# A change to a kernel

A Trainium2 kernel in raw Bass. Each change is traced through the code before it is run; then its result is given, and at the end why.

## The inputs

The reference program's inputs, by name, type and shape:

~~~text
x: float32 [128, 64, 128]
ctx_1024: float32 [128, 64, 128]
L0_attn_Wq: float32 [128, 1024]
L0_attn_bq: float32 [1024]
L0_attn_Wk: float32 [128, 1024]
L0_attn_bk: float32 [1024]
L0_attn_Wv: float32 [128, 1024]
L0_attn_bv: float32 [1024]
L0_attn_Wproj: float32 [1024, 128]
L0_attn_bproj: float32 [128]
L0_attn_wq_feat: float32 [64, 32]
L0_attn_wk_feat: float32 [64, 32]
L0_xattn_Wq: float32 [128, 128]
L0_xattn_bq: float32 [128]
L0_xattn_Wk: float32 [128, 128]
L0_xattn_bk: float32 [128]
L0_xattn_Wv: float32 [128, 128]
L0_xattn_bv: float32 [128]
L0_xattn_Wo: float32 [128, 128]
L0_xattn_bo: float32 [128]
L0_ffn_W_fc: float32 [512, 128]
L0_ffn_ln_w: float32 [512]
L0_ffn_ln_b: float32 [512]
L0_ffn_W_proj: float32 [128, 512]
~~~

## The kernel

This version passes the check below. Parts that the changes do not touch are left out, as marked.

~~~python
import numpy as np
import concourse.bass as bass
from concourse import mybir
from contextlib import ExitStack
NB = 128
T = 64
D = 128
NG = 16
H = 16
SMALL1 = (0, 64, 128, 136, 144, 176)
SMALL2 = (0, 128, 132, 260, 388, 516, 644, 772, 773, 774, 778, 781, 785, 913)
class Passed:
    def __init__(self, e):
        self.e, self.value = e, {}
    def wait_ge(self, sem, value):
# ... lines 16 to 23 stand in the diff
q3@0 gam biasA g4+@0 g5@0 split@1 xb@0 loadc@0 g6@0 g7@0 c0+@0 dT@0 c1+@0 loadx@1 loadx@2 c2+@0 c3@0 xw c4@0 c5+@0 c6@0 c7+@0 bias2 bc0@0 csplit@0
bias3 sbar
"""
PERIOD = """
k0 k1 down0@4 down1@4 k2 score0@2 split@-1 loadc score1@2 o0@1 o1@1 rows@2 st1@1 g0+ g1+ g2+ g3 ap2@3 down2@4 k3 down3@4 ab2@3 q0 prob0@2 prob1@2 st3@4
ap1@1 ap3@4 c0+ c1 pv0@2 x1s@1 ab1@1 ks gs0@3 c2 gs1@3 pv1@2 stat@3 up0@3 up1@3 up2@3 up3@3 q1 gh0@3 oturn0@2 cs0@2 kst q2 cs1@2 oturn1@2 q3 g4 g5 g6
# ... lines 30 to 44 stand in the diff
    on_act, word = word.endswith("+"), word.rstrip("+")
    name = word if word in WHOLE else word.rstrip("0123456789")
    return name, int(word[len(name):] or 0), int(lag or 0), on_act
def plan():
    at = []
    for name, t, n, on_act in map(step, HEAD.split()):
        at.append((name, n, t, on_act))
    for n in range(1, NG - 1):
        for name, t, lag, on_act in map(step, PERIOD.split()):
            if 0 <= n - lag < NG:
                at.append((name, n - lag, t, on_act))
    for name, t, n, on_act in map(step, TAIL.split()):
        at.append((name, NG - n, t, on_act))
    return at
def decoder_kernel(nc, a, out):
# ... lines 60 to 62 left out
    two = range(2)
    with ExitStack() as ctx:
        def sb(name, cols, dt=F32, parts=128):
            return ctx.enter_context(nc.sbuf_tensor(name, [parts, cols], dt))
        def sem(name):
            return ctx.enter_context(nc.semaphore("s_" + name))
# ... lines 69 to 74 stand in the diff
        uses = {}
        for name, s, t, _ in PLAN:
            for i in range(WIDE.get(name, 1) if name in BANKED else 0):
                uses[name, s, WIDE.get(name, 1) * t + i] = (len(uses) % 8, len(uses) // 8 + 1)
        def filled(name, s, t=0):
            b, n = uses[name, s, t]
            return full[b], n
        def emptied(name, s, t=0):
            b, n = uses[name, s, t]
            return empty[b], n
        Qm, Kg, PT, kp = [sb(f"Qm{i}", 2048) for i in two], sb("Kg", 2048), [sb(f"PT{i}", 2048) for i in two], sb("kp", 2048)
        gall, yo = sb("gall", 2048), [sb(f"yo{i}", 512) for i in two]
        g = [gall[:, 512 * t:512 * t + 512] for t in range(4)]
        xs, xT, cxT = [sb(f"xs{i}", 512) for i in two], sb("xT", 512), sb("cxT", 512)
# ... lines 89 to 94 left out
        ident, lnw, xWq, xWk, xWv, xWo, xbv, xbq, xbk, jm, bm, hm, pick = [small2[:, SMALL2[i]:SMALL2[i + 1]] for i in range(13)]
# ... lines 96 to 100 left out
        nbeta, biasA, bias2, bias3 = sb("nbeta", 128), sb("biasA", 128), sb("bias2", 128), sb("bias3", 128)
        tfc, tpj, pick16, bqm, bkm = sb("tfc", 512, F16), sb("tpj", 512, F16), sb("pick16", 128, F16), sb("bqm", 4), sb("bkm", 4)
# ... lines 103 to 105 left out
        qT, xb = sb("qT", 2048), sb("xb", 512)
# ... lines 107 to 110 left out
        x1s, x1h = sb("x1s", 1024, F16), x1T[:, :].bitcast(F16)
        xWh, xWl = sb("xWh", 512, F16), sb("xWl", 512, F16)
        xWqh, xWkh, xWvh, xWoh = [xWh[:, 128 * i:128 * i + 128] for i in range(4)]
        xWql, xWkl, xWvl, xWol = [xWl[:, 128 * i:128 * i + 128] for i in range(4)]
        cxs = sb("cxs", 1024, F16)
        Km, Vblk = [sb(f"Km{i}", 512) for i in two], [sb(f"Vblk{i}", 2048) for i in two]
        Qu, OT = sb("Qu", 512), [sb(f"OT{i}", 512) for i in two]
        mx, Mrow, M2 = [sb(f"mx{i}", 64) for i in two], [sb(f"Mrow{i}", 128, F16, 64) for i in two], [sb(f"M2{i}", 1024, F16) for i in two]
        rs, cn, cT = [sb(f"rs{i}", 32) for i in two], [sb(f"cn{i}", 256) for i in two], [sb(f"cT{i}", 512, F16) for i in two]
        cs = [sb(f"cs{i}", 512, F16) for i in two]
        x2 = [sb(f"x2{i}", 512) for i in two]
        x2s, x2T = sb("x2s", 1024, F16), sb("x2T", 1024, F16)
# ... lines 123 to 129 stand in the diff
        s_xT, s_sel = sem("xT_loaded"), sem("sel")
        s_xs, s_cx = [sem(f"xs{i}_loaded") for i in two], sem("cxT_loaded")
        s_mrow = [sem(f"M{i}_spread") for i in two]
        s_y = [sem(f"y{i}_stored") for i in two]
        s_const, s_zero = sem("constants"), sem("zeros")
        s_hi = {k: sem(k + "_hi") for k in ("wq", "wk")}
        s_rows, s_prep = sem("prep_rows"), sem("prep_ternary")
        s_xh, s_xl = sem("xh"), sem("xl")
        s_De, s_Dv, s_Dblk, s_xb = sem("D_eps"), sem("Dv"), sem("Dblk"), sem("xb")
        s_x1b, s_x2b = sem("x1_biased"), sem("x2_biased")
        s_qm, s_rs = sem("Q_masked"), sem("rs")
        s_nr, s_ms, s_x2c = sem("mean_rstd"), sem("mean_part"), sem("x2_less_mean")
        s_ch, s_cl, s_cT = sem("c_hi"), sem("c_lo"), [sem(f"c{t}_transposed") for t in two]
        s_xwh, s_xwl = sem("xW_hi"), sem("xW_lo")
# ... lines 144 to 150 stand in the diff
        ZEROS = 6
        K4 = KSz[:, 0:1024].rearrange("p (b g c) -> p b g c", b=8, g=4)
        Kown = [KSz[:, 256 * t:256 * t + 288].rearrange("p (b g c) -> p g b c", b=2, g=4)[:, :, :, 0:4] for t in range(4)]
        qG = qT[:, :].rearrange("p (g t n) -> p t g n", g=4, t=4)
        def tile(t, w=128):
            return slice(t * w, t * w + w)
        def pe_program(e):
            w = Passed(e)
            def start(name, s, t=0):
                b, n = uses[name, s, t]
                if n > 1:
                    w.wait_ge(empty[b], n - 1)
                return bank[b], full[b]
# ... lines 164 to 178 left out
            def mh(c2):
# ... lines 180 to 186 left out
                        m = e.matmul(bank[uses["mh", 0, c][0]][:, tile(k)], WvT[r, tile(i)], Wpj[r, tile(i)], start=True, stop=True)
# ... lines 188 to 208 left out
            def gam():
# ... lines 210 to 212 left out
            def sbar():
# ... lines 214 to 218 left out
            def kexp(s, t):
# ... lines 220 to 225 left out
            def qexp(s, g_):
# ... lines 227 to 268 left out
            def gmat(s, b):
# ... lines 270 to 274 left out
            def cmat(s, b):
# ... lines 276 to 284 left out
            def outp(s, half):
# ... lines 286 to 304 left out
            def flip(s):
# ... lines 306 to 310 left out
            def kproj(s):
                bk, done = start("kproj", s)
                w.wait_ge(s_xwl, 1)
# ... lines 314 to 317 left out
            def qproj(s):
                bk, done = start("qproj", s)
                if s in flipped:
                    w.wait_ge(*emptied("flip", s))
                    e.matmul(bk[:, :], xWq[:, :], x1T[:, :], start=True, stop=True).then_inc(done, 1)
                else:
                    w.wait_ge(s_xwl, 1)
# ... lines 325 to 328 left out
            def vproj(s):
                bk, done = start("vproj", s)
                w.wait_ge(s_xwl, 1)
# ... lines 332 to 335 left out
                    m = e.matmul(bk[:, tile(t)], cxs[:, tile(4 + t)], xWvh[:, :], start=False, stop=True)
                m.then_inc(done, 1)
            def score(s, tp):
# ... lines 339 to 345 stand in the diff
                        bk, done = start("score", s, 4 * tp + j)
                        rows = slice(32 * j, 32 * j + 32)
                        for bb in two:
                            b, k = 4 * tp + 2 * bb + t2, 4 * tp + 2 * t2 + bb
                            m = e.matmul(bk[64 * bb:64 * bb + 64, tile(t2, 256)], Qu[rows, tile(b, 64)],
                                         Kg[rows, :].rearrange(by_head, g=4)[:, :, tile(k, 64)], start=True, stop=True)
                        if t2 == 1:
                            m.then_inc(done, 1)
            def rows(s):
                bk, done = start("rows", s)
                for i in range(8):
                    w.wait_ge(*emptied("score", s, i))
                e.transpose(bk[0:64, 0:128], mx[s % 2][:, :], ident[:, :]).then_inc(done, 1)
            def prob(s, tp):
                p = s % 2
# ... lines 361 to 366 stand in the diff
                    for bb in two:
                        e.matmul(bk[64 * bb:64 * bb + 64, :], pick16[32 * j:32 * j + 2, tile(bb, 64)], M2[p][32 * j:32 * j + 2, tile(tp, 512)], start=True, stop=False)
                for t2 in two:
                    for j in range(4):
                        bk, done = start("prob", s, 4 * tp + j)
                        rows = slice(32 * j, 32 * j + 32)
# ... lines 373 to 378 left out
            def pv(s, tp):
                bk, done = start("pv", s, tp)
                w.wait_ge(s_zero, ZEROS)
                w.wait_ge(*emptied("vproj", s))
                for j in range(4):
                    w.wait_ge(*emptied("prob", s, 4 * tp + j))
                for t2 in two:
                    for hh in range(H):
                        g_, j = hh // 4, hh % 4
                        c0 = 512 * j + 256 * t2 + 64 * g_
                        m = e.matmul(bk[32 * j:32 * j + 32, tile(2 * g_ + t2, 64)], V3[s % 2][:, 32 * tp + 16 * t2 + hh, :], PT[tp][:, c0:c0 + 64],
                                     start=True, stop=True)
                m.then_inc(done, 1)
            def oturn(s, tp):
                bk, done = start("oturn", s, tp)
                w.wait_ge(*emptied("pv", s, tp))
# ... lines 395 to 440 stand in the diff
                    fold("wq", WqT, fq, s_WqT)
                elif name == "wk":
                    fold("wk", WkT, fk, s_WkT)
                elif name == "wb":
                    fold_bias()
                elif name == "mh":
# ... lines 447 to 453 left out
                elif name == "gam":
                    gam()
                elif name == "bias3":
                    acc("bias3", lnb, tpr, None, 4)
                elif name == "sbar":
                    sbar()
                elif name in ("ks", "kst", "dT", "bc", "flip", "kproj", "qproj", "vproj", "rows", "flip3"):
# ... lines 461 to 467 stand in the diff
                bk = bank[uses[name, s, t][0]][0:parts, 0:cols]
                w.wait_ge(*filled(name, s, t))
                src = bk if shape is None else bk.rearrange(shape, k=4)
                e.activation(dst, src, ACT.Copy, scale=scale).then_inc(emptied(name, s, t)[0], 1)
            def hi(name, dst):
                w.wait_ge(*filled(name, 0))
                e.activation(dst[:, :], bank[uses[name, 0, 0][0]][:, :], ACT.Copy).then_inc(s_hi[name], 1)
            def mh(c2):
# ... lines 476 to 478 left out
            def nbeta_():
                w.wait_ge(*filled("nbeta", 0))
                e.activation(nb, bank[uses["nbeta", 0, 0][0]][:, 0:128], ACT.Copy)
                copy("nbeta", 0, 0, nbeta[:, :], cols=128, scale=-1e-6)
            def kexp(s, t):
# ... lines 484 to 486 left out
                e.activation(kp[:, tile(t, 512)], bank[uses["k", s, t][0]][:, :], ACT.Exp).then_inc(emptied("k", s, t)[0], 1)
            def qexp(s, g_):
                w.wait_ge(*filled("q", s, g_))
                w.wait_ge(*emptied("wb", 0))
                if s > 0:
                    w.wait_ge(*filled("o", s - 1, 3))
                e.activation(qT[:, tile(g_, 512)], bank[uses["q", s, g_][0]][:, :], ACT.Exp, bias=qb[:, g_:g_ + 1]).then_inc(emptied("q", s, g_)[0], 1)
            def ksum(s):
                if s > 0:
                    w.wait_ge(*filled("kst", s - 1))
                copy("ks", s, 0, KS[:, :])
            def gmat(s, b):
# ... lines 499 to 503 left out
            def cmat(s, b):
# ... lines 505 to 507 left out
            def xw():
                w.wait_ge(s_small2, 16)
                e.activation(xWh[:, :], xWall, ACT.Copy).then_inc(s_xwh, 1)
            def x1hi(s):
                w.wait_ge(s_ln["1"], 4 * s + 4)
                if s > 0:
                    w.wait_ge(s_x1T, 16 * s)
                e.activation(x1s[:, 0:512], x1[s % 2][:, :], ACT.Copy).then_inc(s_x1h, 1)
            def flip(s):
                if s > 0:
                    w.wait_ge(*filled("qproj", s - 1))
                copy("flip", s, 0, x1T[:, :])
            def kproj(s):
                w.wait_ge(s_const, 5)
                if s > 1:
                    w.wait_ge(*filled("prob", s - 2, 7))
                w.wait_ge(*filled("kproj", s))
                bk = bank[uses["kproj", s, 0][0]]
                e.activation(Km[s % 2][:, :], bk[:, :], ACT.Identity, bias=xbk[:, 0:1])
                if s > 0:
                    w.wait_ge(*filled("score", s - 1, 7))
                for g_ in range(4):
                    m = e.activation(Kg[:, tile(g_, 512)], bk[:, :], ACT.Identity, scale=hm[:, g_:g_ + 1], bias=bkm[:, g_:g_ + 1])
                m.then_inc(emptied("kproj", s)[0], 1)
            def qproj(s):
                p = s % 2
                w.wait_ge(s_const, 4)
                if s > 1:
                    w.wait_ge(*filled("prob", s - 2, 7))
# ... lines 537 to 543 stand in the diff
            def vproj(s):
                p = s % 2
                w.wait_ge(s_zero, ZEROS)
                if s > 1:
                    w.wait_ge(*filled("pv", s - 2, 1))
                w.wait_ge(*filled("vproj", s))
                b3 = bank[uses["vproj", s, 0][0]][:, :].rearrange("p (n c) -> p n c", c=8)
                e.activation(V3[p][0:64, :, 0:8], b3[0:64], ACT.Copy)
                e.activation(V3[p][64:128, :, 9:17], b3[64:128], ACT.Copy).then_inc(emptied("vproj", s)[0], 1)
            def rows(s):
# ... lines 554 to 556 left out
            def prob(s, tp):
                w.wait_ge(*filled("prob", s, 4 * tp))
                if s > 0:
                    w.wait_ge(*filled("pv", s - 1, tp))
                else:
                    w.wait_ge(*emptied("biasA", 0))
                    w.wait_ge(*emptied("bias2", 0))
                    w.wait_ge(*emptied("nbeta", 0))
                for j in range(4):
                    i = 4 * tp + j
                    w.wait_ge(*filled("prob", s, i))
                    e.activation(PT[tp][:, tile(j, 512)], bank[uses["prob", s, i][0]][:, :], ACT.Exp, scale=SM).then_inc(emptied("prob", s, i)[0], 1)
            def pv(s, tp):
                if s > 0:
                    w.wait_ge(*filled("oturn", s - 1, tp))
                copy("pv", s, tp, OT[tp][:, :])
            def chi(s, tp):
                w.wait_ge(*emptied("oturn", s, tp))
                if s > 0:
                    w.wait_ge(s_cT[tp], 16 * s)
                e.activation(cs[tp][:, 0:256], cn[tp][:, :], ACT.Copy).then_inc(s_ch, 1)
# ... lines 578 to 601 stand in the diff
                    w.wait_ge(s_gT[t - 2], 16 * (s + 1))
                elif s > 0:
                    w.wait_ge(s_gT[t + 2], 16 * s)
                e.activation(gs[t % 2][:, 0:512], g[t][:, :], ACT.Copy).then_inc(s_gh, 1)
            for name, s, t, on_act in PLAN:
                if name == "wq":
# ... lines 608 to 618 left out
                elif name in ("biasA", "bias2", "bias3"):
                    copy(name, 0, 0, {"biasA": biasA, "bias2": bias2, "bias3": bias3}[name][:, :], cols=128)
                elif name == "sbar":
                    for k in ("wq", "wk", "wb"):
                        w.wait_ge(*emptied(k, 0))
                    copy("sbar", 0, 0, Sneg, cols=128, scale=-1.0)
                elif name == "nbeta":
# ... lines 626 to 637 stand in the diff
                e.memset(ones[:, :], 1.0).then_inc(s_const, 1)
                e.memset(mhalf[:, :], -0.5).then_inc(s_const, 1)
                e.memset(KSz[:, :], 0.0).then_inc(s_const, 1)
            def lo(name, dst):
                w.wait_ge(s_hi[name], 1)
                e.tensor_tensor(dst[1][:, :], bank[uses[name, 0, 0][0]][:, :], dst[0][:, :], ALU.subtract).then_inc(emptied(name, 0)[0], 1)
            def xw():
                w.wait_ge(s_xwh, 1)
                w.wait_ge(s_small2, 16)
                e.tensor_tensor(xWl[:, :], xWall, xWh[:, :], ALU.subtract).then_inc(s_xwl, 1)
            def sel_():
                w.wait_ge(s_const, 1)
                w.wait_ge(s_small2, 16)
                e.tensor_scalar(sel, ones[:, :], bm[:, 2:3], None, ALU.mult).then_inc(s_sel, 1)
            def bias_cols():
                w.wait_ge(*filled("wb", 0))
                e.tensor_copy(qb[:, :], bank[uses["wb", 0, 0][0]][:, 0:4]).then_inc(emptied("wb", 0)[0], 1)
            def gam():
# ... lines 656 to 660 left out
                w.wait_ge(*filled("gam", 0))
                e.tensor_scalar(hg[:, 0:2], bk[:, 0:2], 1.0 / 65536, 1e-6, ALU.mult, ALU.add).then_inc(emptied("gam", 0)[0], 1)
                w.wait_ge(*emptied("gam", 0))
                e.tensor_scalar(hg[:, 2:4], hg[:, 0:2], -0.5, None, ALU.mult).then_inc(s_prep, 1)
                w.wait_ge(s_prep, 1)
                e.tensor_scalar(hg[:, 0:2], hg[:, 0:2], 0.5, None, ALU.mult).then_inc(s_rows, 1)
# ... lines 667 to 683 left out
                e.tensor_copy(KS[:, :], bank[uses["ks", s, 0][0]][:, :]).then_inc(emptied("ks", s)[0], 1)
            def flip(s):
# ... lines 686 to 688 left out
                e.tensor_copy(x1T[:, :], bank[uses["flip", s, 0][0]][:, :]).then_inc(emptied("flip", s)[0], 1)
            def pv(s, tp):
# ... lines 691 to 693 left out
                e.tensor_copy(OT[tp][:, :], bank[uses["pv", s, tp][0]][:, :]).then_inc(emptied("pv", s, tp)[0], 1)
# ... lines 695 to 706 left out
            def denom(s):
# ... lines 708 to 710 left out
                e.tensor_scalar(De[:, :], bank[uses["dT", s, 0][0]][:, 0:64], 1e-6, None, ALU.add).then_inc(emptied("dT", s)[0], 1)
                w.wait_ge(*emptied("dT", s))
# ... lines 713 to 715 left out
            def broadcast(s):
                for g_ in range(4):
                    w.wait_ge(*emptied("q", s, g_))
                for t in range(4):
                    w.wait_ge(*filled("bc", s, t))
                    e.tensor_tensor(qG[:, t], qG[:, t], bank[uses["bc", s, t][0]][:, :].rearrange("p (g n) -> p g n", g=4),
                                    ALU.mult).then_inc(emptied("bc", s, t)[0], 1)
            def gmat(s, b):
# ... lines 724 to 728 left out
                e.tensor_copy(GT[b % 4][:, :], bank[uses["g", s, b][0]][:, :]).then_inc(emptied("g", s, b)[0], 1)
            def cmat(s, b):
# ... lines 731 to 733 left out
                e.tensor_copy(Cb[b][:, :], bank[uses["c", s, b][0]][:, :]).then_inc(emptied("c", s, b)[0], 1)
            def outp(s, half):
                p = s % 2
                w.wait_ge(s_xb, s + 1)
                if s > 1:
                    w.wait_ge(*emptied("proj", s - 2, 1))
                for t in (2 * half, 2 * half + 1):
                    w.wait_ge(*filled("o", s, t))
# ... lines 742 to 747 stand in the diff
                if s > 0:
                    w.wait_ge(s_rstd[k], s)
                if s > 0 and k == "4":
                    w.wait_ge(s_nr, s)
                for t in range(4):
                    e.bn_aggr(mv[k][:, 2 * t:2 * t + 2], st[k][:, 6 * t:6 * t + 6]).then_inc(s_mv[k], 1)
                w.wait_ge(s_mv[k], 4 * s + 4)
            def apply(k, s, x):
                w.wait_ge(s_rstd[k], s + 1)
                for t in range(4):
                    e.tensor_scalar(x[:, tile(t)], x[:, tile(t)], mv[k][:, 2 * t:2 * t + 1], rstd[k][:, t:t + 1], ALU.subtract, ALU.mult).then_inc(s_ln[k], 1)
            def qproj(s):
# ... lines 760 to 764 left out
                m.then_inc(emptied("qproj", s)[0], 1)
            def score(s, tp):
                if s > 1:
                    w.wait_ge(*filled("rows", s - 2))
                for j in range(4):
                    i = 4 * tp + j
                    c0 = 16 * j + 8 * tp
                    w.wait_ge(*filled("score", s, i))
                    e.tensor_reduce(mx[s % 2][:, c0:c0 + 8], bank[uses["score", s, i][0]][:, :].rearrange("p (n k) -> p n k", k=64), AX.X, ALU.max).then_inc(emptied("score", s, i)[0], 1)
            def oturn(s, tp):
                n = 2 * s + tp + 1
                b3 = bank[uses["oturn", s, tp][0]][:, :].rearrange("p (m c) -> p m c", c=32)
                to = cn[tp][:, :].rearrange("p (b m c) -> p m b c", b=2, m=16)
                r3 = rs[tp][:, :].rearrange("p (m b) -> p m b", b=2)
                w.wait_ge(*filled("oturn", s, tp))
                e.reciprocal(r3, b3[:, :, 8:18:9]).then_inc(s_rs, 1)
# ... lines 781 to 784 left out
                e.tensor_tensor(to, own, r3.unsqueeze(3).to_broadcast([128, 16, 2, 8]), ALU.mult).then_inc(emptied("oturn", s, tp)[0], 1)
            def proj(s, tp):
                p = s % 2
                w.wait_ge(s_x1b, s + 1)
                if s > 1:
                    w.wait_ge(*emptied("down", s - 2, 3))
                w.wait_ge(*filled("proj", s, tp))
                e.tensor_tensor(x2[p][:, tile(tp, 256)], bank[uses["proj", s, tp][0]][:, 0:256], x1[s % 2][:, tile(tp, 256)], ALU.add).then_inc(emptied("proj", s, tp)[0], 1)
# ... lines 793 to 808 stand in the diff
                w.wait_ge(s_x2c, s + 1)
                if s > 1:
                    w.wait_ge(s_y[p], 16 * (s // 2))
# ... lines 812 to 817 stand in the diff
                    lo("wq", Wqf)
                elif name == "wk":
                    lo("wk", Wkf)
                elif name == "wb":
                    bias_cols()
                elif name == "gam":
                    gam()
                elif name == "xw":
                    xw()
                elif name == "nbeta":
# ... lines 828 to 835 stand in the diff
                    x, ready = {"st1": (x1, "o"), "st2": (x2, "proj"), "st3": (yo, "down")}[name]
                    stats(name[2], s, [x[s % 2][:, tile(i)] for i in range(4)], ready)
                elif name in ("ap1", "ap2", "ap3"):
                    apply(name[2], s, {"ap1": x1, "ap2": x2, "ap3": yo}[name][s % 2])
                elif name == "flip3":
                    flip3(s)
                elif name == "stat":
# ... lines 843 to 850 stand in the diff
                for i in two:
                    n = 3 * i
                    w.wait_ge(s_zero, n)
                    e.memset(Vblk[i][:, :], 0.0).then_inc(s_zero, 1)
# ... lines 855 to 859 left out
            def split(s):
                p = s % 2
                w.wait_ge(s_xT, 16 * (s + 1))
                if s > 1:
                    w.wait_ge(*filled("q", s - 2, 3))
                e.tensor_copy(xh[p][:, :], xT[:, :]).then_inc(s_xh, 1)
                w.wait_ge(s_xh, s + 1)
                e.tensor_tensor(xl[p][:, :], xT[:, :], xh[p][:, :], ALU.subtract).then_inc(s_xl, 1)
            def csplit(s):
                w.wait_ge(s_cx, 16 * (s + 1))
                if s > 0:
                    w.wait_ge(*filled("kproj", s - 1))
                    w.wait_ge(*filled("vproj", s - 1))
                e.tensor_copy(cxs[:, 0:512], cxT[:, :]).then_inc(s_cxh, 1)
                w.wait_ge(s_cxh, s + 1)
                e.tensor_tensor(cxs[:, 512:1024], cxT[:, :], cxs[:, 0:512], ALU.subtract).then_inc(s_cxl, 1)
# ... lines 876 to 884 left out
            def denom(s):
# ... lines 886 to 889 left out
                e.tensor_tensor(Dblk[:, :].rearrange("p (b n) -> p b n", b=2), Dv[:, :].unsqueeze(1).to_broadcast([128, 2, 64]),
                                bm[:, 0:2].unsqueeze(2).to_broadcast([128, 2, 64]), ALU.mult).then_inc(s_Dblk, 1)
            def root(k, s):
                w.wait_ge(s_mv[k], 4 * s + 4)
                e.tensor_scalar(ve[k][:, :], mv[k][:, 1::2], 1e-5, 1.0, ALU.add, ALU.mult).then_inc(s_ve[k], 1)
# ... lines 895 to 897 left out
            def st(k, s):
                if s > 0:
                    w.wait_ge(s_ln[k], 4 * s)
                root(k, s)
            def x1lo(s):
                w.wait_ge(s_ln["1"], 4 * s + 4)
                w.wait_ge(s_x1h, s + 1)
                e.tensor_tensor(x1s[:, 512:1024], x1[s % 2][:, :], x1s[:, 0:512], ALU.subtract).then_inc(s_x1l, 1)
            def ab1(s):
                w.wait_ge(s_ln["1"], 4 * s + 4)
                w.wait_ge(*emptied("bias2", 0))
                if s in flipped:
                    w.wait_ge(*filled("flip", s))
                else:
                    w.wait_ge(s_x1l, s + 1)
                addbias(x1[s % 2], x1[s % 2], bias2).then_inc(s_x1b, 1)
            def ap2(s):
                x = x2[s % 2]
                w.wait_ge(s_ln["2"], 4 * s + 4)
                if s > 0:
                    w.wait_ge(s_x2T, 16 * s)
                e.tensor_copy(x2s[:, 0:512], x[:, :]).then_inc(s_x2h, 1)
                w.wait_ge(s_x2h, s + 1)
# ... lines 921 to 927 stand in the diff
                w.wait_ge(*emptied("bias3", 0))
                addbias(x2[s % 2], x2[s % 2], bias3).then_inc(s_x2b, 1)
            def gscale(s, t):
                w.wait_ge(s_Wff, 32)
                w.wait_ge(s_st["4"], 4 * s + t + 1)
                e.tensor_tensor(g[t][:, :], g[t][:, :], lnr[:, :], ALU.mult).then_inc(s_gs, 1)
            def glo(s, t):
                w.wait_ge(s_gh, 4 * s + t + 1)
                w.wait_ge(s_gs, 4 * s + t + 1)
                e.tensor_tensor(gs[t % 2][:, 512:1024], g[t][:, :], gs[t % 2][:, 0:512], ALU.subtract).then_inc(s_gl, 1)
            def stat(s):
                if s > 0:
                    w.wait_ge(*emptied("down", s - 1, 3))
                root("4", s)
                w.wait_ge(s_rstd["4"], s + 1)
                e.tensor_tensor(nr[:, :], mv["4"][:, 0::2], rstd["4"][:, :], ALU.mult).then_inc(s_nr, 1)
                w.wait_ge(s_nr, s + 1)
                w.wait_ge(*emptied("sbar", 0))
                w.wait_ge(s_x2b, s + 1)
                w.wait_ge(s_x2T, 16 * min(s + 1, NG - len(by_pe)))
                e.tensor_tensor(ms.rearrange("p (t d) -> p t d", t=4), Sneg.unsqueeze(1).to_broadcast([128, 4, 128]),
# ... lines 949 to 954 stand in the diff
                e.tensor_tensor(cs[tp][:, 256:512], cn[tp][:, :], cs[tp][:, 0:256], ALU.subtract).then_inc(s_cl, 1)
            for name, s, t, on_act in PLAN:
                if name == "zeros":
# ... lines 958 to 963 stand in the diff
                    {"gs": gscale, "gl": glo, "cs": clo}[name](s, t)
        def sp_program(e):
            w = Passed(e)
# ... lines 967 to 984 left out
            def loadx(s):
                p = s % 2
                if s > 0:
                    w.wait_ge(s_xl, s)
                e.dma_start(xT[:, :], a["xT"][s]).then_inc(s_xT, 16)
# ... lines 990 to 993 left out
            def loadc(s):
# ... lines 995 to 997 left out
            def rows(s):
                p = s % 2
                if s > 1:
                    w.wait_ge(*filled("prob", s - 2, 7))
                w.wait_ge(*emptied("rows", s))
                for bb in two:
                    e.dma_start(M2[p][bb:128:32, :].rearrange("p (m n) -> p m n", n=64), Mrow[p][:, tile(bb, 64)]).then_inc(s_mrow[p], 16)
            def x1turn(s):
                w.wait_ge(s_x1l, s + 1)
                if s > 0:
                    w.wait_ge(*filled("qproj", s - 1))
                e.dma_start(x1h[:, :].rearrange("p (n c) -> p n c", n=8), x1s[:, :], transpose=True).then_inc(s_x1T, 16)
            def ap2(s):
                w.wait_ge(s_x2l, s + 1)
                if s > 0:
                    w.wait_ge(*filled("up", s - 1, 3))
                e.dma_start(x2T[:, :].rearrange("p (n c) -> p n c", n=8), x2s[:, :], transpose=True).then_inc(s_x2T, 16)
            def glo(s, t):
                w.wait_ge(s_gl, 4 * s + t + 1)
                if s > 0:
                    w.wait_ge(*filled("down", s - 1, t))
                e.dma_start(gT[t][:, :].rearrange("p (n c) -> p n c", n=8), gs[t % 2][:, :], transpose=True).then_inc(s_gT[t], 16)
            def cturn(s, tp):
                w.wait_ge(s_cl, 2 * s + tp + 1)
                if s > 0:
                    w.wait_ge(*filled("proj", s - 1, tp))
# ... lines 1024 to 1031 stand in the diff
                elif name in ("loadx", "loadc", "rows", "ap3") or name == "ap2" and s not in by_pe:
                    {"loadx": loadx, "loadc": loadc, "rows": rows, "ap2": ap2, "ap3": ap3}[name](s)
                elif name == "x1s":
                    x1turn(s)
                elif name == "gl":
                    glo(s, t)
# ... lines 1038 to 1044 stand in the diff
            sp_program(e)
        @block.gpsimd
        def _(e):
            pool_program(e)
        @block.scalar
        def _(e):
            act_program(e)
        @block.vector
        def _(e):
            dve_program(e)
        @block.tensor
        def _(e):
# ... lines 1057 to 1069 left out
def kernel(**inputs):
# ... lines 1071 to 1097 left out
    xb = [w[f"L0_xattn_b{k}"].reshape(4, 4, 8).transpose(1, 2, 0).reshape(128, 1) for k in "qk"]
# ... lines 1099 to 1117 left out
~~~

## The check

Each version is built for the chip and then run in the instruction-level simulator with its race detector on. The run must end, and the outputs must be finite and agree with the reference within bounds. A version can fail by a data race, a semaphore race, a deadlock, NaN or inf, wrong values, a read of memory that it has not written, or a refusal by the build. The simulator fills memory that was never written with NaN and refuses most reads of bytes that still belong to an earlier tile.

## Change 1, to the kernel above

~~~diff
--- before.py
+++ after.py
@@ -16,8 +16,8 @@
         if self.value.get(sem.name, 0) < value:
             self.e.wait_ge(sem, value)
             self.value[sem.name] = value
-WIDE = {"score": 4, "prob": 4, "mh": 2, "bc": 4, "o": 2}
-BANKED = "k q ks kst dT bc g c o flip kproj vproj qproj score rows prob pv oturn proj flip3 up turn down wq wk wb mh biasA bias2 nbeta gam bias3 sbar".split()
+WIDE = {"score": 4, "prob": 4, "mh": 2, "bc": 4, "o": 2, "flip3": 2}
+BANKED = "k q ks kst dT bc g c o flip kproj vproj qproj score rows prob pv oturn cturn proj flip3 up turn down wq wk wb mh biasA bias2 nbeta gam bias3 sbar".split()
 WHOLE = "small1 small2 x1s flip3 ab1 ab2 st1 st2 st3 ap1 ap2 ap3 bias2 bias3".split()
 HEAD = """
 wb wk wq k0@0 small1 k1@0 zeros WkT k2@0 WqT split@0 k3@0 q0@0 q1@0 ks@0 g0+@0 g1+@0 loadx@0 mh0 mh1 Wvp g2+@0 g3+@0 bv q2@0 small2 kst@0 Wff nbeta
@@ -30,15 +30,15 @@
 gs2@3 gl0@3 g7 gh1@3 qproj@1 gl1@3 kproj@1 c3 dT c4+ c5 c6 gs3@3 c7+ proj0@2 csplit proj1@2 vproj@1 xb gh2@3 st2@2 gl2@3 loadx@-2 gl3@3 gh3@3 bc0
 """
 TAIL = """
-k0@1 k1@1 score0@3 ap2@4 k2@1 ab2@4 kproj@2 xb@1 score1@3 o0@2 o1@2 st1@2 rows@3 g0+@1 gs0@4 g1@1 down0@5 down1@5 down2@5 up0@4 up1@4 ap1@2 down3@5 up2@4
-up3@4 x1s@2 k3@1 stat@4 g2@1 g3@1 prob0@3 c0@1 gh0@4 gs1@4 c1@1 loadc@1 prob1@3 c2@1 qproj@2 ks+@1 gl0@4 pv0+@3 gs2@4 gh1@4 gs3@4 gl1@4 pv1+@3 q0@1
-cs0@3 kst@1 oturn0@3 q1@1 cs1@3 oturn1@3 gl2@4 ab1@2 csplit@1 gh2@4 down0@4 score0@2 gl3@4 score1@2 gh3@4 c3+@1 vproj@2 proj0@3 q2@1 q3@1 proj1@3
+k0@1 k1@1 score0@3 ap2@4 k2@1 ab2@4 kproj@2 xb@1 score1@3 o0@2 o1@2 st1@2 rows@3 g0+@1 gs0@4 g1@1 down0@5 down1@5 down2@5 up0@4 up1@4 ap1@2 down3@5
+up2@4 up3@4 x1s@2 k3@1 stat@4 g2@1 g3@1 prob0@3 c0@1 gh0@4 gs1@4 c1@1 loadc@1 prob1@3 c2@1 qproj@2 ks+@1 gl0@4 pv0+@3 gs2@4 gh1@4 gs3@4 gl1@4 pv1+@3
+q0@1 cs0@3 kst@1 oturn0@3 q1@1 cs1@3 oturn1@3 gl2@4 ab1@2 csplit@1 gh2@4 down0@4 score0@2 gl3@4 score1@2 gh3@4 c3+@1 vproj@2 proj0@3 q2@1 q3@1 proj1@3
 st2@3 down1@4 rows@2 g4+@1 g5+@1 g6@1 ap2@3 g7+@1 c4@1 dT@1 c5@1 c6@1 down2@4 prob0@2 st3@5 bc0@1 ab2@3 c7@1 gs0@3 up0@3 down3@4 up1@3 stat@3 ap3@5
 up2@3 up3@3 kproj@1 o0@1 o1@1 st1@1 st3@4 vproj@1 pv0+@2 gs1@3 gh0@3 prob1@2 ap1@1 gs2@3 cs0@2 flip@1 oturn0@2 gl0@3 qproj@1 pv1+@2 oturn1@2 score0@1
 score1@1 down0@3 gh1@3 proj0@2 gl1@3 gl2@3 down1@3 gh2@3 cs1@2 gh3@3 gs3@3 rows@1 down2@3 proj1@2 gl3@3 prob0@1 prob1@1 st2@2 ap2@2 ap3@4 ab2@2
-down3@3 st3@3 flip3@2 pv0+@1 pv1@1 oturn0@1 up0@2 ab1@1 cs0@1 up1@2 oturn1@1 cs1@1 stat@2 ap3@3 up2@2 up3@2 proj0@1 proj1@1 st2@1 turn0@2 turn1@2
-turn2@2 ap2@1 turn3@2 flip3@1 down0@2 down1@2 down2@2 ab2@1 down3@2 st3@2 up0@1 up1@1 stat@1 up2@1 up3@1 turn0@1 turn1@1 turn2@1 turn3@1 ap3@2 down0@1
-down1@1 down2@1 down3@1 st3@1 ap3@1
+down3@3 st3@3 tw@1 flip3@2 pv0+@1 pv1@1 oturn0@1 up0@2 ab1@1 cturn0@1 up1@2 oturn1@1 cturn1@1 stat@2 ap3@3 up2@2 up3@2 proj0@1 proj1@1 st2@1 turn0@2
+turn1@2 turn2@2 ap2@1 turn3@2 flip3@1 down0@2 down1@2 down2@2 ab2@1 down3@2 st3@2 up0@1 up1@1 stat@1 up2@1 up3@1 turn0@1 turn1@1 turn2@1 turn3@1 ap3@2
+down0@1 down1@1 down2@1 down3@1 st3@1 ap3@1
 """
 def step(word):
     word, _, lag = word.partition("@")
@@ -69,6 +69,7 @@
         PLAN = plan()
         flipped = {s for name, s, t, _ in PLAN if name == "flip"}
         by_pe = sorted({s for name, s, t, _ in PLAN if name == "turn"})
+        cross_by_pe = {s for name, s, t, _ in PLAN if name == "cturn"}
         bank = [ctx.enter_context(nc.psum_tensor(f"bank{i}", [128, 512], F32)) for i in range(8)]
         full = [sem(f"bank{i}_full") for i in range(8)]
         empty = [sem(f"bank{i}_empty") for i in range(8)]
@@ -123,7 +124,7 @@
         ms = x2s[:, :].bitcast(F32)
         gs, gTs, lnr = [sb(f"gs{i}", 1024, F16) for i in two], sb("gT", 4096, F16), sb("lnr", 512)
         gT = [gTs[:, 1024 * t:1024 * t + 1024] for t in range(4)]
-        gTc = [gTs[:, :].rearrange("p (t h c n) -> p t h c n", t=4, h=2, c=4)[:, :, :, c, :] for c in range(4)]
+        gT32, cT32, tpw = [v.bitcast(F32) for v in gT], [v[:, :].bitcast(F32) for v in cT], xT
         st, mv, ve, rstd = [{k: sb(n + k, c) for k in "1234"} for n, c in (("st", 24), ("mv", 8), ("ve", 4), ("rstd", 4))]
         V3 = [v[:, :].rearrange("p (n c) -> p n c", c=32) for v in Vblk]
         s_small1, s_WkT, s_WqT, s_Wvp, s_small2, s_Wff, s_bv = [sem(n + "_loaded") for n in ("small1", "WkT", "WqT", "Wvp", "small2", "Wff", "bv")]
@@ -144,7 +145,7 @@
         s_cxh, s_cxl = sem("ctx_hi"), sem("ctx_lo")
         s_x1h, s_x1l, s_x1T = sem("x1_hi"), sem("x1_lo"), sem("x1_transposed")
         s_x2h, s_x2l, s_x2T = sem("x2_hi"), sem("x2_lo"), sem("x2_transposed")
-        s_x2hp, s_ghp = sem("x2_hi_by_pe"), sem("gT_hi_by_pe")
+        s_x2hp, s_tpw, s_qu = sem("x2_hi_by_pe"), sem("W_proj_scaled"), sem("Q_unmasked")
         s_gs, s_gh, s_gl, s_gT = sem("g_scaled"), sem("g_hi"), sem("g_lo"), [sem(f"g{t}_transposed") for t in range(4)]
         by_head = "p (g n) -> p g n"
         s_st, s_mv, s_ve, s_rstd, s_ln = [{k: sem(f"ln{k}_{n}") for k in "1234"} for n in ("stats", "mean", "var_eps", "rstd", "done")]
@@ -339,7 +340,7 @@
                 p = s % 2
                 for j in range(4):
                     bk, done = start("score", s, 4 * tp + j)
-                w.wait_ge(*emptied("qproj", s))
+                w.wait_ge(s_qu, s + 1)
                 w.wait_ge(*emptied("kproj", s))
                 for t2 in two:
                     for j in range(4):
@@ -361,6 +362,7 @@
                 for j in range(4):
                     bk, done = start("prob", s, 4 * tp + j)
                 w.wait_ge(s_prep, 6)
+                w.wait_ge(*emptied("qproj", s))
                 w.wait_ge(s_mrow[p], 32 * (s // 2 + 1))
                 for j in range(4):
                     bk, done = start("prob", s, 4 * tp + j)
@@ -395,46 +397,60 @@
                 for k in range(4):
                     m = e.transpose(bk[:, tile(k)], OT[tp][:, tile(k)], ident[:, :])
                 m.then_inc(done, 1)
+            def cturn(s, tp):
+                bk, done = start("cturn", s, tp)
+                w.wait_ge(*emptied("oturn", s, tp))
+                for bb in two:
+                    m = e.transpose(bk[:, tile(bb)], cn[tp][:, tile(bb)], ident[:, :])
+                m.then_inc(done, 1)
             def proj(s, tp):
                 bk, done = start("proj", s, tp)
-                w.wait_ge(s_xwl, 1)
-                w.wait_ge(s_cT[tp], 16 * (s + 1))
-                for bb in two:
-                    e.matmul(bk[:, tile(bb)], cT[tp][:, tile(bb)], xWoh[:, :], start=True, stop=False)
-                    e.matmul(bk[:, tile(bb)], cT[tp][:, tile(2 + bb)], xWoh[:, :], start=False, stop=False)
-                    m = e.matmul(bk[:, tile(bb)], cT[tp][:, tile(bb)], xWol[:, :], start=False, stop=True)
+                if s in cross_by_pe:
+                    w.wait_ge(*emptied("cturn", s, tp))
+                    for bb in two:
+                        m = e.matmul(bk[:, tile(bb)], cT32[tp][:, tile(bb)], xWo[:, :], start=True, stop=True)
+                else:
+                    w.wait_ge(s_xwl, 1)
+                    w.wait_ge(s_cT[tp], 16 * (s + 1))
+                    for bb in two:
+                        e.matmul(bk[:, tile(bb)], cT[tp][:, tile(bb)], xWoh[:, :], start=True, stop=False)
+                        e.matmul(bk[:, tile(bb)], cT[tp][:, tile(2 + bb)], xWoh[:, :], start=False, stop=False)
+                        m = e.matmul(bk[:, tile(bb)], cT[tp][:, tile(bb)], xWol[:, :], start=False, stop=True)
                 m.then_inc(done, 1)
             def flip3(s):
-                bk, done = start("flip3", s)
-                for t in range(4):
-                    w.wait_ge(s_ln["2"], 4 * s + t + 1)
-                    m = e.transpose(bk[:, tile(t)], x2[s % 2][:, tile(t)], ident[:, :])
-                m.then_inc(done, 1)
+                for h in two:
+                    bk, done = start("flip3", s, h)
+                    for t in (2 * h, 2 * h + 1):
+                        w.wait_ge(s_ln["2"], 4 * s + t + 1)
+                        m = e.transpose(bk[:, tile(t % 2)], x2[s % 2][:, tile(t)], ident[:, :])
+                    m.then_inc(done, 1)
             def up(s, t):
                 bk, done = start("up", s, t)
                 w.wait_ge(s_prep, 6)
                 if s in by_pe:
-                    w.wait_ge(*emptied("flip3", s))
+                    w.wait_ge(*emptied("flip3", s, t // 2))
                 else:
                     w.wait_ge(s_x2T, 16 * (s + 1))
                 e.matmul(bk[:, :], x2T[:, tile(t)], tfc[:, :], start=True, stop=False)
                 e.matmul(bk[:, :], x2T[:, tile(4 + t)], tfc[:, :], start=False, stop=True).then_inc(done, 1)
-            def turn(s, c):
-                bk, done = start("turn", s, c)
-                for t in range(4):
-                    w.wait_ge(*emptied("up", s, t))
-                    m = e.transpose(bk[:, tile(t)], g[t][:, tile(c)], ident[:, :])
+            def turn(s, t):
+                bk, done = start("turn", s, t)
+                w.wait_ge(*emptied("up", s, t))
+                for c in range(4):
+                    m = e.transpose(bk[:, tile(c)], g[t][:, tile(c)], ident[:, :])
                 m.then_inc(done, 1)
             def down(s, t):
                 bk, done = start("down", s, t)
                 if s in by_pe:
+                    w.wait_ge(s_tpw, 1)
+                    w.wait_ge(*emptied("turn", s, t))
                     for c in range(4):
-                        w.wait_ge(*emptied("turn", s, c))
+                        m = e.matmul(bk[:, 0:128], gT32[t][:, tile(c)], tpw[:, tile(c)], start=(c == 0), stop=(c == 3))
                 else:
                     w.wait_ge(s_gT[t], 16 * (s + 1))
-                for c in range(4):
-                    e.matmul(bk[:, 0:128], gT[t][:, tile(c)], tpj[:, tile(c)], start=(c == 0), stop=False)
-                    m = e.matmul(bk[:, 0:128], gT[t][:, tile(4 + c)], tpj[:, tile(c)], start=False, stop=(c == 3))
+                    for c in range(4):
+                        e.matmul(bk[:, 0:128], gT[t][:, tile(c)], tpj[:, tile(c)], start=(c == 0), stop=False)
+                        m = e.matmul(bk[:, 0:128], gT[t][:, tile(4 + c)], tpj[:, tile(c)], start=False, stop=(c == 3))
                 m.then_inc(done, 1)
             for name, s, t, on_act in PLAN:
                 if name == "wq":
@@ -461,7 +477,7 @@
                     {"ks": ksum, "kst": ksum_turn, "dT": denom, "bc": broadcast, "flip": flip, "kproj": kproj, "qproj": qproj, "vproj": vproj, "rows": rows, "flip3": flip3}[name](s)
                 elif name in BANKED:
                     {"k": kexp, "q": qexp, "g": gmat, "c": cmat, "o": outp, "score": score, "prob": prob, "pv": pv,
-                     "oturn": oturn, "proj": proj, "up": up, "turn": turn, "down": down}[name](s, t)
+                     "oturn": oturn, "cturn": cturn, "proj": proj, "up": up, "turn": turn, "down": down}[name](s, t)
         def act_program(e):
             w = Passed(e)
             def copy(name, s, t, dst, parts=128, cols=512, scale=1.0, shape=None):
@@ -537,7 +553,7 @@
                 w.wait_ge(*filled("qproj", s))
                 if s > 0:
                     w.wait_ge(*filled("score", s - 1, 7))
-                e.activation(Qu[:, :], bank[uses["qproj", s, 0][0]][:, :], ACT.Identity, bias=xbq[:, 0:1])
+                e.activation(Qu[:, :], bank[uses["qproj", s, 0][0]][:, :], ACT.Identity, bias=xbq[:, 0:1]).then_inc(s_qu, 1)
                 for g_ in two:
                     m = e.activation(Qm[p][:, tile(g_, 512)], bank[uses["qproj", s, 0][0]][:, :], ACT.Identity, scale=hm[:, g_:g_ + 1], bias=bqm[:, g_:g_ + 1])
                 m.then_inc(s_qm, 1)
@@ -578,24 +594,27 @@
             def flip3(s):
                 if s > 0:
                     w.wait_ge(*filled("up", s - 1, 3))
-                w.wait_ge(*filled("flip3", s))
-                e.activation(x2T[:, 0:512], bank[uses["flip3", s, 0][0]][:, :], ACT.Copy).then_inc(s_x2hp, 1)
+                for h in two:
+                    w.wait_ge(*filled("flip3", s, h))
+                    e.activation(x2T[:, tile(h, 256)], bank[uses["flip3", s, h][0]][:, 0:256], ACT.Copy).then_inc(s_x2hp, 1)
             def up(s, t):
                 w.wait_ge(*filled("up", s, t))
                 if s == 0:
                     w.wait_ge(*emptied("bias3", 0))
                     w.wait_ge(*emptied("sbar", 0))
                 elif s - 1 in by_pe:
-                    w.wait_ge(*filled("turn", s - 1, 3))
+                    w.wait_ge(*filled("turn", s - 1, t))
                 else:
                     w.wait_ge(s_gl, 4 * s - 3 + t)
                 e.activation(g[t][:, :], bank[uses["up", s, t][0]][:, :], ACT.Gelu).then_inc(emptied("up", s, t)[0], 1)
-            def turn(s, c):
-                if s > 0:
-                    w.wait_ge(*filled("down", s - 1, 3))
-                w.wait_ge(*filled("turn", s, c))
-                b3 = bank[uses["turn", s, c][0]][:, :].rearrange("p (t n) -> p t n", t=4)
-                e.activation(gTc[c][:, :, 0, :], b3, ACT.Copy, scale=lnw[:, c:c + 1]).then_inc(s_ghp, 1)
+            def cturn(s, tp):
+                if s > 0:
+                    w.wait_ge(*filled("proj", s - 1, tp))
+                copy("cturn", s, tp, cT32[tp][:, :], cols=256)
+            def turn(s, t):
+                if s > 0:
+                    w.wait_ge(*filled("down", s - 1, t))
+                copy("turn", s, t, gT32[t][:, :])
             def ghi(s, t):
                 w.wait_ge(s_gs, 4 * s + t + 1)
                 if t > 1:
@@ -626,12 +645,12 @@
                     nbeta_()
                 elif name in ("kproj", "qproj", "vproj", "rows", "flip3"):
                     {"kproj": kproj, "qproj": qproj, "vproj": vproj, "rows": rows, "flip3": flip3}[name](s)
-                elif name in ("k", "q", "prob", "up", "gh", "turn"):
-                    {"k": kexp, "q": qexp, "prob": prob, "up": up, "gh": ghi, "turn": turn}[name](s, t)
+                elif name in ("k", "q", "prob", "up", "gh"):
+                    {"k": kexp, "q": qexp, "prob": prob, "up": up, "gh": ghi}[name](s, t)
                 elif on_act and name in ("ks", "flip"):
                     {"ks": ksum, "flip": flip}[name](s)
                 elif on_act:
-                    {"g": gmat, "c": cmat, "pv": pv}[name](s, t)
+                    {"g": gmat, "c": cmat, "pv": pv, "cturn": cturn, "turn": turn}[name](s, t)
         def dve_program(e):
             w = Passed(e)
             def constants_():
@@ -742,6 +761,8 @@
                     e.tensor_tensor(x1[p][:, tile(t)], bank[uses["o", s, t][0]][:, 0:128], xb[:, tile(t)], ALU.add).then_inc(emptied("o", s, t)[0], 1)
             def stats(k, s, x, ready):
                 for t in range(4):
+                    if k == "3" and s == NG - 1:
+                        continue
                     w.wait_ge(*emptied(ready, s, t // 2 if ready == "proj" else t))
                     e.bn_stats(st[k][:, 6 * t:6 * t + 6], x[t]).then_inc(s_st[k], 1)
                 w.wait_ge(s_st[k], 4 * s + 4)
@@ -793,16 +814,24 @@
             def flip3(s):
                 if s > 0:
                     w.wait_ge(*filled("up", s - 1, 3))
-                w.wait_ge(s_x2hp, by_pe.index(s) + 1)
-                e.tensor_tensor(x2T[:, 512:1024], bank[uses["flip3", s, 0][0]][:, :], x2T[:, 0:512], ALU.subtract).then_inc(emptied("flip3", s)[0], 1)
+                for h in two:
+                    w.wait_ge(s_x2hp, 2 * by_pe.index(s) + h + 1)
+                    e.tensor_tensor(x2T[:, tile(2 + h, 256)], bank[uses["flip3", s, h][0]][:, 0:256], x2T[:, tile(h, 256)],
+                                    ALU.subtract).then_inc(emptied("flip3", s, h)[0], 1)
             def stat(s):
                 if s > 0:
                     w.wait_ge(*emptied("down", s - 1, 3))
                 stats("4", s, [g[t][:, :] for t in range(4)], "up")
-            def turn(s, c):
-                w.wait_ge(s_ghp, 4 * by_pe.index(s) + c + 1)
-                b3 = bank[uses["turn", s, c][0]][:, :].rearrange("p (t n) -> p t n", t=4)
-                e.scalar_tensor_tensor(gTc[c][:, :, 1, :], b3, lnw[:, c:c + 1], gTc[c][:, :, 0, :], ALU.mult, ALU.subtract).then_inc(emptied("turn", s, c)[0], 1)
+            def cturn(s, tp):
+                if s > 0:
+                    w.wait_ge(*filled("proj", s - 1, tp))
+                w.wait_ge(*filled("cturn", s, tp))
+                e.tensor_copy(cT32[tp][:, :], bank[uses["cturn", s, tp][0]][:, 0:256]).then_inc(emptied("cturn", s, tp)[0], 1)
+            def turn(s, t):
+                if s > 0:
+                    w.wait_ge(*filled("down", s - 1, t))
+                w.wait_ge(*filled("turn", s, t))
+                e.tensor_copy(gT32[t][:, :], bank[uses["turn", s, t][0]][:, :]).then_inc(emptied("turn", s, t)[0], 1)
             def down(s, t):
                 p = s % 2
                 w.wait_ge(s_rstd["4"], s + 1)
@@ -812,6 +841,9 @@
                 w.wait_ge(*filled("down", s, t))
                 e.scalar_tensor_tensor(yo[p][:, tile(t)], bank[uses["down", s, t][0]][:, 0:128], rstd["4"][:, t:t + 1], x2[p][:, tile(t)],
                                        ALU.mult, ALU.add).then_inc(emptied("down", s, t)[0], 1)
+                if s == NG - 1:
+                    w.wait_ge(*emptied("down", s, t))
+                    e.bn_stats(st["3"][:, 6 * t:6 * t + 6], yo[p][:, tile(t)]).then_inc(s_st["3"], 1)
             constants_()
             for name, s, t, on_act in PLAN:
                 if name == "wq":
@@ -828,8 +860,8 @@
                     sel_()
                 elif not on_act and name in ("ks", "flip"):
                     {"ks": ksum, "flip": flip}[name](s)
-                elif not on_act and name in ("g", "c", "pv"):
-                    {"g": gmat, "c": cmat, "pv": pv}[name](s, t)
+                elif not on_act and name in ("g", "c", "pv", "cturn", "turn"):
+                    {"g": gmat, "c": cmat, "pv": pv, "cturn": cturn, "turn": turn}[name](s, t)
                 elif name == "qproj":
                     qproj(s)
                 elif name in ("st1", "st2", "st3"):
@@ -843,8 +875,8 @@
                     stat(s)
                 elif name in ("kst", "dT", "bc"):
                     {"kst": ksum_turn, "dT": denom, "bc": broadcast}[name](s)
-                elif name in ("bc", "o", "score", "oturn", "proj", "turn", "down"):
-                    {"o": outp, "score": score, "oturn": oturn, "proj": proj, "turn": turn, "down": down}[name](s, t)
+                elif name in ("o", "score", "oturn", "proj", "down"):
+                    {"o": outp, "score": score, "oturn": oturn, "proj": proj, "down": down}[name](s, t)
         def pool_program(e):
             w = Passed(e)
             def zeros():
@@ -921,7 +953,7 @@
                 e.tensor_tensor(x2s[:, 512:1024], x[:, :], x2s[:, 0:512], ALU.subtract).then_inc(s_x2l, 1)
             def ab2(s):
                 if s in by_pe:
-                    w.wait_ge(*filled("flip3", s))
+                    w.wait_ge(*filled("flip3", s, 1))
                     w.wait_ge(s_ln["2"], 4 * s + 4)
                 else:
                     w.wait_ge(s_x2l, s + 1)
@@ -949,6 +981,11 @@
                                 nr[:, :].unsqueeze(2).to_broadcast([128, 4, 128]), ALU.mult).then_inc(s_ms, 1)
                 w.wait_ge(s_ms, s + 1)
                 e.tensor_tensor(x2[s % 2][:, :], x2[s % 2][:, :], ms, ALU.add).then_inc(s_x2c, 1)
+            def scaled(s):
+                w.wait_ge(s_prep, 6)
+                w.wait_ge(s_xl, s + 1)
+                e.tensor_tensor(tpw[:, :].rearrange("p (c n) -> p c n", c=4), tpj[:, :].rearrange("p (c n) -> p c n", c=4),
+                                lnw[:, :].unsqueeze(2).to_broadcast([128, 4, 128]), ALU.mult).then_inc(s_tpw, 1)
             def clo(s, tp):
                 w.wait_ge(*emptied("oturn", s, tp))
                 w.wait_ge(s_ch, 2 * s + tp + 1)
@@ -958,6 +995,8 @@
                     zeros()
                 elif name in ("st1", "st2", "st3"):
                     st(name[2], s)
+                elif name == "tw":
+                    scaled(s)
                 elif name in ("split", "csplit", "xb", "dT", "x1s", "ab1", "ab2", "stat") or name == "ap2" and s not in by_pe:
                     {"split": split, "csplit": csplit, "xb": xbias, "dT": denom, "x1s": x1lo, "ab1": ab1, "ap2": ap2, "ab2": ab2, "stat": stat}[name](s)
                 elif name in ("gs", "gl", "cs"):
@@ -1024,8 +1063,14 @@
                 e.dma_start(cT[tp][:, :].rearrange("p (n c) -> p n c", n=4), cs[tp][:, :], transpose=True).then_inc(s_cT[tp], 16)
             def ap3(s):
                 p = s % 2
+                if s == NG - 1:
+                    w.wait_ge(s_ln["3"], 4 * s + 2)
+                    e.dma_start(out[s][:, 0:256], yo[p][:, 0:256]).then_inc(s_y[p], 16)
                 w.wait_ge(s_ln["3"], 4 * s + 4)
-                e.dma_start(out[s], yo[p][:, :]).then_inc(s_y[p], 16)
+                if s < NG - 1:
+                    e.dma_start(out[s], yo[p][:, :]).then_inc(s_y[p], 16)
+                else:
+                    e.dma_start(out[s][:, 256:512], yo[p][:, 256:512]).then_inc(s_y[p], 16)
             for name, s, t, on_act in PLAN:
                 if name in ("small1", "WkT", "WqT", "Wvp", "small2", "Wff", "bv"):
                     weights(name)
@@ -1038,7 +1083,7 @@
                 elif name == "cs":
                     cturn(s, t)
             for p in two:
-                w.wait_ge(s_y[p], 16 * (NG // 2))
+                w.wait_ge(s_y[p], 16 * (NG // 2 + p))
         block = ctx.enter_context(nc.Block())
         @block.sync
         def _(e):
~~~

### Trace

1. Hunks in order.
- `WIDE`/`BANKED`: `flip3` takes two banks, `cturn` joins the rotation.
- `TAIL`: adds `tw@1`; `cs0@1`, `cs1@1` become `cturn0@1`, `cturn1@1`, placed before their `oturn`.
- `cross_by_pe` = {15}; `gT32`, `cT32` are fp32 views; `tpw` aliases `xT`.
- `s_ghp` goes; `s_tpw`, `s_qu` come.
- PE: `score` waits `s_qu`; `prob` waits `emptied("qproj")`; new `cturn`; fp32 `proj` and `down` for late groups; `flip3` in halves; `up`, `turn` per tile; dispatch.
- ACT: `s_qu` increment; `flip3` halves; `up` wait; `cturn`, `turn` only with `+`.
- DVE: `stats` skip for s=15; `flip3` halves; `cturn`, `turn` copies; `bn_stats` inside `down`; dispatch.
- Pool: `ab2` wait, `scaled`, dispatch.
- SP: split last store, final `s_y` wait.

2. Parsing. `tw@1` gives ("tw", s=15, t=0); `cturn0@1` gives ("cturn", 15, 0); `flip3` stays whole through `WHOLE`. `by_pe` = [14, 15]. No `cturn` or `turn` word carries `+`, so both are evacuated by DVE. PE ignores `tw`, which is not in `BANKED`.

3. Bank numbering over the end of the tail, counted from `flip3@2` = b, in plan order.
- flip3(14,0)=b, flip3(14,1)=b+1, pv(15,0)=b+2, pv(15,1)=b+3, oturn(15,0)=b+4, up(14,0)=b+5, cturn(15,0)=b+6, up(14,1)=b+7.
- oturn(15,1)=b+8, cturn(15,1)=b+9, up(14,2)=b+10, up(14,3)=b+11, proj(15,0)=b+12, proj(15,1)=b+13, turn(14,0..2)=b+14..16, turn(14,3)=b+17.
- flip3(15,0/1)=b+18,19; down(14,0..3)=b+20..23; up(15,0..3)=b+24..27; turn(15,0..3)=b+28..31; down(15,0..3)=b+32..35.
Each `start` waits for the use eight earlier to be emptied.

4. Is the order of `cturn` right? The printed tail reads `pv0+@1 pv1@1 oturn0@1 up0@2 ab1@1 cturn0@1 up1@2 oturn1@1 cturn1@1`. Each `cturn` follows its own `oturn`, so "placed before" in step 1 is wrong. PE `cturn(15,0)` waits `emptied("oturn",15,0)`, raised by the DVE `tensor_tensor` into `cn[0]`, which DVE issues earlier in its stream. DVE `cturn(15,0)` waits `filled("proj",14,0)` (`proj0@2`, earlier) and `filled("cturn",15,0)`. No cycle here.

5. Bank reuse in the tail. oturn(15,1)=b+8 needs flip3(14,0) emptied by DVE `flip3(14)`, which waits `s_x2hp` ≥ 2·0+0+1=1; ACT raises it after `filled("flip3",14,0)`. For s=15 the values are 3 and 4, matching four ACT increments. turn(14,0)=b+14 needs cturn(15,0), and turn(14,3)=b+17 needs cturn(15,1); both are earlier on DVE. flip3(15,0)=b+18 needs up(14,2), emptied by ACT Gelu. down(14,0)=b+20 needs proj(15,0). Every predecessor's evacuation lies earlier in plan order, and each use has one `full` and one `empty` increment.

6. `flip3` halves. Bank h holds tiles 2h, 2h+1 at columns 0:256. ACT writes `x2T[:, 256h:256h+256]`, DVE writes `tile(2+h,256)` = 512+256h. `up(s,3)` reads `tile(3)` = 384:512 and `tile(7)` = 896:1024, both half 1, and waits `emptied("flip3",s,1)`. ACT and DVE read the same bank in sequence through `s_x2hp`. Overwrite of `x2T` waits `filled("up",s-1,3)`; the Trainium skill, TensorE: Matmul & The Clock Gate, states that matmuls finish in program order. Pool `ab2` overwrites `x2` after `filled("flip3",s,1)`, which covers all four transposes.

7. `s_qu`. ACT raises it once per `qproj`, so s+1 marks `Qu` of group s. `score` reads `Qu` and `Kg` only. The wait on `emptied("qproj")` moves to `prob`, which so still follows DVE's `qproj` increment; the lines of DVE `qproj` and the `Qm` reads in `prob` are left out. Does PE overwrite the qproj bank early? `start` still waits `empty[b]`. The rewrite of `Qu` waits `filled("score",s-1,7)`.

8. `cT32`. `cT` is 512 fp16 = 1024 B = 256 fp32, matching `cols` 0:256. Previous writer of `cT[tp]` is the DMA transpose of s=14; PE `proj(14,tp)` waited `s_cT[tp]` ≥ 240 before `filled`, and DVE waits that `filled`. `proj(15)` uses `xWo` from `small2`; PE passed `s_xwl` earlier, and `xw` waited `s_small2`. Both operands are fp32. The old path laid block bb of `cs` at `tile(bb)`; the PE transpose of `cn[tp][:, tile(bb)]` gives the same block. Is `cn[tp]` still being read when DVE writes it for s=15? That wait sits in left-out lines 781 to 784, for readers of s=14, which are unchanged. No printed wait needs `s_ch`, `s_cl` or `s_cT` for s=15.

9. `turn`. Bank column block c holds `g[t][:, tile(c)]` transposed; `gT32[t]` is 2048 B = 512 fp32. Overwrite waits `filled("down",s-1,t)`; for s=14 that implies `s_gT[t]` ≥ 224 from `down(13,t)`. ACT `up(15,t)` waits `filled("turn",14,t)` for the PE read of `g[t]`. Does DVE `stat(14)` still read `g[t]` then? The old chain: `bn_stats` is on DVE before `flip3(15)`. PE `up(15,t)` waits `emptied("flip3",15,·)`, raised by a later DVE instruction. More firmly, bank b+24 needs turn(14,2) emptied, and DVE passed `s_st["4"]` ≥ 60 in `stats` before either increment. Ordered.

10. `tpw` in `xT`. Pool `scaled(15)` waits `s_xl` ≥ 16, the last `split`, which `split@-1` runs at n=14. That subtraction waited `s_xh`, and `split` waited `s_xT` ≥ 256. `loadx` waits `s_xl` alone before overwriting `xT`, and no load follows s=15. `s_prep` ≥ 6 is the wait `up` uses for `tfc`; the writers of `tpj` are left out. `lnw` is columns 128:132, four wide, broadcast to [128,4,128]: `tpw[p,c,n] = tpj[p,c,n]·lnw[p,c]`, the same factor the old path applied to partition p of chunk c. Is `small2` loaded for Pool? Pool passed `s_ln["2"]` waits that descend from `proj`, `s_xwl` and `s_small2`. Mixed fp16/fp32 inputs in SBUF on Pool match `xl = xT - xh`; no PSUM operand. PE `down` waits `s_tpw` ≥ 1.

11. Moved `bn_stats` for s=15. It writes `st["3"]`, last read by `bn_aggr` of s=14. DVE passed `s_mv["3"]` ≥ 60 in `st3@2`, which precedes `down0@1`. It waits `emptied("down",15,t)` for `yo`. Four increments bring `s_st["3"]` from 60 to 64, the value `stats` waits for.

12. Stores. `s_ln["3"]` ≥ 62 covers tiles 0 and 1 of `yo[1]`. `s_y[0]` totals 8·16=128; `s_y[1]` gets 7·16+32=144 = 16·9. Is an intermediate wait ambiguous? DVE `down(15)` waits 16·7=112; both new DMAs come after `ap3(15)`, which follows that wait. The only later wait is the full 144, and the Trainium skill, DMA: Bandwidth & Descriptors, warns only of partial counts. The slices assume `out[s]` is [128,512]; its view is left out, and the old store from `yo[p][:, :]` fits that shape.

13. Pool `stat` waits `s_x2T` ≥ 16·14 with `by_pe` unchanged. The net semaphore count rises by one.

14. Weighing. No certain fault appears in the printed lines. The riskiest new access is Pool's write into `xT` as `tpw`, closed by `w.wait_ge(s_xl, s + 1)` and read behind `w.wait_ge(s_tpw, 1)`. Residual risk lies in a race from the shifted bank rotation or the loosened `score` wait, and in the unseen shape of `out[s]`. The forecast is a pass.

Verdict before the run: it passes the check (chance of passing: 77 in 100).

### Result

The version passed the check.

## Why change 1 passed

A near version failed with a data race:

~~~text
PsumBankConflict: PSUM bank conflict (core 0): DVE READ(bank0) and the earlier Activation READ(bank0) both use PSUM bank 0, partitions 0-31, and nothing orders them: the earlier instruction is Activation instruction #708 and engine DVE is only synchronized with Activation instructions through #707.
Prior Instruction I-3343 : ACT Activation out=[dt.float16@x2T_set+256:[[1024, 128], [1, 256]]] in=[dt.float32@bank0_set+256:[[512, 128], [1, 256]], 0, 1, 0] func=ActivationFunctionType.Copy  update:S[s_x2_hi_by_pe]++1
[cut]
~~~

From that version to this one (the hunks that bear on the fault; 3 others are left out):

~~~diff
--- before.py
+++ after.py
@@ -17,5 +17,5 @@
             self.e.wait_ge(sem, value)
             self.value[sem.name] = value
-WIDE = {"score": 4, "prob": 4, "mh": 2, "bc": 4, "o": 2}
+WIDE = {"score": 4, "prob": 4, "mh": 2, "bc": 4, "o": 2, "flip3": 2}
 BANKED = "k q ks kst dT bc g c o flip kproj vproj qproj score rows prob pv oturn cturn proj flip3 up turn down wq wk wb mh biasA bias2 nbeta gam bias3 sbar".split()
 WHOLE = "small1 small2 x1s flip3 ab1 ab2 st1 st2 st3 ap1 ap2 ap3 bias2 bias3".split()
@@ -419,16 +419,15 @@
                 m.then_inc(done, 1)
             def flip3(s):
-                bk, done = start("flip3", s)
-                for t in range(4):
-                    w.wait_ge(s_ln["2"], 4 * s + t + 1)
-                    m = e.transpose(bk[:, tile(t)], x2[s % 2][:, tile(t)], ident[:, :])
-                m.then_inc(done, 1)
+                for h in two:
+                    bk, done = start("flip3", s, h)
+                    for t in (2 * h, 2 * h + 1):
+                        w.wait_ge(s_ln["2"], 4 * s + t + 1)
+                        m = e.transpose(bk[:, tile(t % 2)], x2[s % 2][:, tile(t)], ident[:, :])
+                    m.then_inc(done, 1)
             def up(s, t):
                 bk, done = start("up", s, t)
                 w.wait_ge(s_prep, 6)
-                if s in by_pe and t < 2:
-                    w.wait_ge(s_x2lp, by_pe.index(s) + 1)
-                elif s in by_pe:
-                    w.wait_ge(*emptied("flip3", s))
+                if s in by_pe:
+                    w.wait_ge(*emptied("flip3", s, t // 2))
                 else:
                     w.wait_ge(s_x2T, 16 * (s + 1))
@@ -596,7 +595,7 @@
                 if s > 0:
                     w.wait_ge(*filled("up", s - 1, 3))
-                w.wait_ge(*filled("flip3", s))
                 for h in two:
-                    e.activation(x2T[:, tile(h, 256)], bank[uses["flip3", s, 0][0]][:, tile(h, 256)], ACT.Copy).then_inc(s_x2hp, 1)
+                    w.wait_ge(*filled("flip3", s, h))
+                    e.activation(x2T[:, tile(h, 256)], bank[uses["flip3", s, h][0]][:, 0:256], ACT.Copy).then_inc(s_x2hp, 1)
             def up(s, t):
                 w.wait_ge(*filled("up", s, t))
@@ -818,6 +817,6 @@
                 for h in two:
                     w.wait_ge(s_x2hp, 2 * by_pe.index(s) + h + 1)
-                    m = e.tensor_tensor(x2T[:, tile(2 + h, 256)], bank[uses["flip3", s, 0][0]][:, tile(h, 256)], x2T[:, tile(h, 256)], ALU.subtract)
-                    m.then_inc(emptied("flip3", s)[0] if h else s_x2lp, 1)
+                    e.tensor_tensor(x2T[:, tile(2 + h, 256)], bank[uses["flip3", s, h][0]][:, 0:256], x2T[:, tile(h, 256)],
+                                    ALU.subtract).then_inc(emptied("flip3", s, h)[0], 1)
             def stat(s):
                 if s > 0:
~~~

The most fragile place is `flip3`, where ScalarE and VectorE both read transposes from PSUM, half by half. The deciding rule is in the Trainium skill, PSUM — Partial Sum Buffer: two engines on one bank × quadrant at once collide, reads and disjoint columns included. The message applies the same rule.

The near version kept both halves in `bank[uses["flip3", s, 0][0]]`. The message names I-3343, the Copy from `bank0_set+256`, which is half 1. It is Activation instruction #708, and DVE is synchronized only through #707. The DVE instruction is cut off. The printed lines fix it as the half-0 subtraction: its `w.wait_ge(s_x2hp, 2 * by_pe.index(s) + h + 1)` covers only the half-0 Copy, issued directly before #708, while the half-1 subtraction waits for #708 itself.

Here `"flip3": 2` and `start("flip3", s, h)` give each half its own bank, and both engines read `bank[uses["flip3", s, h][0]][:, 0:256]`. Each bank has one ScalarE read, and the same `s_x2hp` wait (1, 2 for s=14; 3, 4 for s=15) puts VectorE behind it. ScalarE's second Copy overlaps VectorE only in another bank. `up` waits `emptied("flip3", s, t // 2)` for its half.

Before the change, one Copy read the whole bank and VectorE waited for it. Behaviour on a chip: not run.

The trace in hindsight. Step 6 decided it: one bank per half, with the two engines' reads ordered by `s_x2hp`. Step 14 ranked `tpw` riskiest, while the near run points to `flip3`.

One false step: step 1 says the `cturn` words are "placed before their `oturn`"; each follows its `oturn`, as step 4 corrected. The bank offsets and semaphore values of steps 3 to 13 recount correctly.

Steps 7, 8, 10 and 12 rested on left-out lines: DVE `qproj`, the wait on `cn`, the writers of `tpj`, the dtype of `xh`, the view of `out`. The pass settles these, the shifted rotation and the loosened `score` wait for the simulator.

To carry over. When a PSUM evacuation shared by ScalarE and VectorE is split into pieces, check that each VectorE read waits for every ScalarE read of that bank × quadrant that could overlap it; where each piece has its own bank, that is the ScalarE read of the same piece. Disjoint columns of one bank do not separate them.
